# A change to a kernel

A Trainium2 kernel in Tile. Each change is traced through the code before it is run; then its result is given, and at the end why.

## The inputs

From the reference program:

~~~python
kernel_name = 'mk_conv_preact_d2_conv_nchw256_f8a961'
def setup_inputs(seed: int = 0):
    np.random.seed(seed)
    _w = jnp.asarray
    def _rec_inputs():
        import jax
        import jax.numpy as jnp
        _gk = jax.random.key(seed)
        x = -0.0002928 + 1 * jax.random.normal(jax.random.fold_in(_gk, 1), (4, 256, 64, 64), jnp.float32)
        return x
    x = _rec_inputs()
    def _L0_conv_setup():
        import jax, jax.numpy as jnp
        import numpy as np
        from jax import lax
        NUM_HEADS = 8
        HEAD_DIM = 32
        DIM = NUM_HEADS * HEAD_DIM
        SR = 2
        B, H, W = (4, 64, 64)
        key = jax.random.key(seed)
        ks = jax.random.split(key, 6)
        x = jax.random.normal(ks[0], (B, DIM, H, W), dtype=jnp.float32)
        Wq = jax.random.normal(ks[1], (DIM, DIM), dtype=jnp.float32) * (1.0 / np.sqrt(DIM))
        Wk = jax.random.normal(ks[2], (DIM, DIM, SR, SR), dtype=jnp.float32) * (1.0 / np.sqrt(DIM * SR * SR))
        Wv = jax.random.normal(ks[3], (DIM, DIM, SR, SR), dtype=jnp.float32) * (1.0 / np.sqrt(DIM * SR * SR))
        rel_h = jax.random.normal(ks[4], (1, NUM_HEADS, HEAD_DIM, 1, H // SR), dtype=jnp.float32)
        rel_w = jax.random.normal(ks[5], (1, NUM_HEADS, HEAD_DIM, W // SR, 1), dtype=jnp.float32)
        return {'x': x, 'Wq': Wq, 'Wk': Wk, 'Wv': Wv, 'rel_h': rel_h, 'rel_w': rel_w}
    _L0_conv_all = _L0_conv_setup()
    _L0_conv_in = {k: v for k, v in _L0_conv_all.items() if k in ('Wq', 'Wk', 'Wv', 'rel_h', 'rel_w', )}
    del _L0_conv_all
    def _L1_conv_setup():
        import jax, jax.numpy as jnp
        import numpy as np
        from jax import lax
        DIM = 256
        NUM_HEADS = 8
        AREA = 4
        HEAD_DIM = DIM // NUM_HEADS
        def _conv1x1(x, w, b):
            return jnp.einsum('bchw,oc->bohw', x, w) + b[None, :, None, None]
        def _dwconv7(x, w, b):
            y = lax.conv_general_dilated(x, w, window_strides=(1, 1), padding=[(3, 3), (3, 3)], dimension_numbers=('NCHW', 'OIHW', 'NCHW'), feature_group_count=x.shape[1])
            return y + b[None, :, None, None]
        key = jax.random.key(seed)
        ks = jax.random.split(key, 7)
        B, C, H, W = (4, DIM, 64, 64)
        x = jax.random.normal(ks[0], (B, C, H, W), dtype=jnp.float32)
        s = 0.02
        w_qkv = jax.random.normal(ks[1], (3 * C, C), dtype=jnp.float32) * s
        b_qkv = jnp.zeros((3 * C,), dtype=jnp.float32)
        w_pe = jax.random.normal(ks[2], (C, 1, 7, 7), dtype=jnp.float32) * s
        b_pe = jnp.zeros((C,), dtype=jnp.float32)
        w_proj = jax.random.normal(ks[3], (C, C), dtype=jnp.float32) * s
        b_proj = jnp.zeros((C,), dtype=jnp.float32)
        return {'x': x, 'w_qkv': w_qkv, 'b_qkv': b_qkv, 'w_pe': w_pe, 'b_pe': b_pe, 'w_proj': w_proj, 'b_proj': b_proj}
    _L1_conv_all = _L1_conv_setup()
    _L1_conv_in = {k: v for k, v in _L1_conv_all.items() if k in ('w_qkv', 'b_qkv', 'w_pe', 'b_pe', 'w_proj', 'b_proj', )}
    del _L1_conv_all
    return {
        "x": x,
        "L0_conv_Wq": _L0_conv_in["Wq"],
        "L0_conv_Wk": _L0_conv_in["Wk"],
        "L0_conv_Wv": _L0_conv_in["Wv"],
        "L0_conv_rel_h": _L0_conv_in["rel_h"],
        "L0_conv_rel_w": _L0_conv_in["rel_w"],
        "L1_conv_w_qkv": _L1_conv_in["w_qkv"],
        "L1_conv_b_qkv": _L1_conv_in["b_qkv"],
        "L1_conv_w_pe": _L1_conv_in["w_pe"],
        "L1_conv_b_pe": _L1_conv_in["b_pe"],
        "L1_conv_w_proj": _L1_conv_in["w_proj"],
        "L1_conv_b_proj": _L1_conv_in["b_proj"],
    }
~~~

## The kernel

This version passes the check below. Parts that the changes do not touch are left out, as marked.

~~~python
from collections import deque
from contextlib import ExitStack
import concourse.bass as bass
import concourse.tile as tile
from concourse import mybir
from concourse.masks import make_identity
from concourse._compat import with_exitstack
FP = mybir.dt.float32
I32 = mybir.dt.int32
AF = mybir.ActivationFunctionType
ALU = mybir.AluOpType
AX = mybir.AxisListType
P = 128
B, C, HH, WW = 4, 256, 64, 64
N = HH * WW
# ... lines 16 to 19 left out
RA = HH // NAREA
MK = 1024
NKT = MK // P
CH = 512
NCH = N // CH
RC = CH // WW
HALO = 3
# ... lines 27 to 39 left out
BLOCKS = [("A", b) for b in range(B)] + [("B", b) for b in range(B)]
UNITS = 2 * NCH
PHASES = -(-2 * len(BLOCKS) * UNITS * NKT // 3)
# ... lines 43 to 60 left out
):
# ... lines 62 to 69 left out
    xmid = [[dram.tile([P, CT, CH], FP, name=f"xmid_{b}_{c}") for c in range(NCH)] for b in range(B)]
    vala = [[dram.tile([4, HD, NH, 4 * TX, XT], FP, name=f"vala_{b}_{a}") for a in range(NAREA)] for b in range(B)]
    vals = [dram.tile([HH + 2 * HALO, TX, C, XT], FP, name=f"vals_{b}") for b in range(B)]
    conv = [dram.tile([C, HD, NY, WW // TX], FP, name=f"conv_{b}") for b in range(B)]
# ... lines 74 to 84 left out
    for c in range(NCH):
# ... lines 86 to 141 left out
    def at(g, j, f):
        g, j = g + int(j // NKT), int(j % NKT)
        plan.setdefault((g, j), []).append(f)
    side, quick, quick_at = deque(), deque(), [-9]
    now, last = [-1], len(BLOCKS) * UNITS * NKT
    phase = [0]
    upcoming, held = [], []
    def task(parts, f, *args, due, ready=None):
        side.append([parts, f(*args), False, ready, due * NKT])
    def task_at(step, parts, f, *args, due, ready=None, lag=1):
        expected = [step * 2 // 3 + 1 + lag, parts]
        upcoming.append(expected)
        def give():
            upcoming.remove(expected)
            task(parts, f, *args, due=due, ready=ready)
        at(0, step, give)
# ... lines 158 to 187 left out
    def pressure():
        total, most = 0, 0.0
        for parts, _, started, ready, due in sorted(side, key=lambda t: t[4]):
            if started or ready is None or ready():
                total += parts
                most = max(most, total / max((due - now[0]) / 1.5 - 1, 1))
# ... lines 194 to 243 left out
    def stats_of(key):
        if key not in stats:
            stats[key] = pool.tile([P, CT, NCH, 6], FP, tag="st", name=f"st_{key[0]}{key[1]}", bufs=2)
# ... lines 247 to 251 left out
    def plan_norm(key, g, j):
# ... lines 253 to 287 left out
        if key == ("A", 0):
            at(g - 1, 0, lambda: keep_busy(44))
        at(g, j, aggregate)
        at(g, j + (2 if g >= 0 else 1), lambda: soon(lambda: quietly(means, 4)))
        at(g, j + (6 if g >= 0 else 3), lambda: soon(lambda: quietly(variances, 10)))
# ... lines 293 to 313 left out
            accs[g] = pool.tile([P, 4, CH], FP, tag="acc", name="acc", bufs=2)
        return accs[g]
    def pair_of(h):
        return slice(2 * (h % 2), 2 * (h % 2) + 2)
    def acc_half(g, u):
        return acc_of(g).rearrange("p (l b) (u n) -> p u b l n", l=2, u=2)[:, u]
    def parts_of(f):
        full, half = (3 * f + 1) // 2, (3 * f // 2 + 1, 0) if f % 2 == 0 else (3 * f // 2, 1)
        return (full if full < last else None), (half if half[0] < last else None)
    def score_product(out, s, h, cols):
        g, j = divmod(s, NKT)
        rows, unit = slice(HD * h, HD * h + HD), units[g]
        return [
            T.matmul(
                out[n : n + WIDE], lhsT=unit[2]()[rows, unit[0], j * P + n : j * P + n + WIDE],
                rhs=unit[1]()[rows, cols], start=True, stop=True,
            )
            for n in range(0, P, WIDE)
        ]
    def scores(f):
        full, half = parts_of(f)
        a, b, c = [ps_banks(n, "s") for n in ((0, 1, 2) if f % 2 == 0 else (0, 2, 1))]
        every = slice(0, CH)
        def half_product(h):
            u = half[1]
            return score_product(
                c[:, h // 2, HC * (h % 2) : HC * (h % 2) + HC], half[0], h, slice(HC * u, HC * u + HC)
            )
        if half is not None:
            for h in (1, 3):
                for first in half_product(h):
                    first.then_inc(in_bank, 1)
                    tc.add_to_no_dep_group(f"first_{f}", first.ins)
                    tc.no_tile_sem_insts.add(first.ins.name)
                    bank_count[0] += 1
        for h in (0, 2, 1, 3):
            score_product((a, b)[h % 2][:, h // 2, :], full, h, every)
        if half is not None:
            second = [product for h in (0, 2) for product in half_product(h)]
            second[0].wait_op(in_bank, bank_count[0], "sem-ge")
            tc.declare_fence(second[0].ins, group=f"first_{f}")
        def exp_full(n):
            g, j = divmod(full, NKT)
            if j == 0:
                p = acc_of(g)[:, pair_of(n), :]
            else:
                p = pool.tile([P, 2, CH], FP, tag="p", name="p", bufs=PB)
            made_p[full, n] = p
            S.activation(p, (a, b)[n], AF.Exp, scale=SCALE)
        def exp_half():
            if half is None:
                return
            (g, j), u = divmod(half[0], NKT), half[1]
            if j == 0:
                p = acc_half(g, u)
            else:
                p = pool.tile([P, 2, CH], FP, tag="p", name="p", bufs=PB).rearrange("p b (l n) -> p b l n", l=2)
            made_p[half[0], 2 + u] = p
            S.activation(p, c.rearrange("p b (l n) -> p b l n", l=2), AF.Exp, scale=SCALE)
        return [lambda: exp_full(0), lambda: exp_full(1), exp_half]
    def weighted(s, av, u=None):
        g, j = divmod(s, NKT)
        unit, v = units[g], units[g][3]()
        for h in range(4):
            if u is None:
                out, rhs = av[HD * h : HD * h + HD, :], made_p[s, h % 2][:, h // 2, :]
            else:
                out = av[HD * h : HD * h + HD, HC * u : HC * u + HC]
                rhs = made_p[s, 2 + u][:, h // 2, h % 2, :]
            T.matmul(
                out, lhsT=v[:, j, unit[0] * P + HD * h : unit[0] * P + HD * h + HD], rhs=rhs,
                start=(j == 0 and not u), stop=(j == NKT - 1), skip_group_check=True,
            )
    def add_up(s, n):
        g = s // NKT
        p, acc = made_p[s, n], acc_of(g)
        to = acc[:, pair_of(n), :] if n < 2 else acc_half(g, n - 2)
        V.tensor_add(to, to, p)
    def divisors(g, *extra):
        dens[g] = ps_side("den") if g < len(units) - 1 else ps_banks(2, "den")[:, 0, :]
# ... lines 394 to 400 stand in the diff
                    dens[g][HD * h : HD * h + HD, :], lhsT=ones, rhs=p(h),
                    start=(n == 0), stop=(n == len(sets) - 1),
                )
    def divide(g, unit):
        den_sb = pool.tile([P, CH], FP, tag="cout", name="den_sb", bufs=2)
        few = pool.tile([P, 2, CH // HD], FP, tag="few", name="few", bufs=2)
        S.copy(den_sb, dens.pop(g))
        G.dma_start(few[:, 0, :], den_sb[0:P:HD, :].rearrange("h (q n) -> h q n", n=CH // HD))
        made = {}
        def reciprocals():
            rb = made["rb"] = pool.tile([P, CH], FP, tag="rb", name="rb", bufs=1)
            recs = dram.tile([4, CH], FP, tag="recs", name=f"recs_{g}", bufs=4)
            V.reciprocal(few[:, 1, :], few[:, 0, :])
            V.tensor_reduce(sums[:, :, g], few, AX.X, ALU.add)
            G.dma_start(recs.rearrange("h (q n) -> (h q) n", n=CH // HD), few[:, 1, :])
            for h in range(4):
                G.dma_start(rb[HD * h : HD * h + HD, :], recs[h : h + 1, :].to_broadcast([HD, CH]))
        def multiply():
            V.tensor_mul(unit[4]()[:, unit[0], :], avs.pop(g), made["rb"])
        end = len(units) - 1 - g
        at(*((g + 2, 0) if end > 2 else (g + 1, 6 if end == 2 else 5)), reciprocals)
# ... lines 422 to 428 stand in the diff
        return atts[key]
    def plan_a(b, u, prep):
        key = ("A", b)
        early = prep - (5 if b == 1 else 8 if b else 0)
        areas = {}
        seen = {}
        def look(c):
            seen[c] = first[c] if b == 0 else load_chunk(b, c, "xs")
        def add_stats(c, t):
            V.bn_stats(out=stats_of(key)[:, t, c, :], in_=seen[c][:, t, :])
        taps, fetched = {}, {}
        def load(a):
            fetched["a", a] = phase[0] if now[0] >= 0 else -4
            areas[a] = [first[2 * a + half] if b == 0 else load_chunk(b, 2 * a + half, "xa") for half in range(2)]
        def make_taps(a, n):
            t, i, half = n // 4, n // 2 % 2, n % 2
            if n == 0:
                h = pool.tile([P, CT, TA], FP, tag="h", name=f"taps_{b}_{a}", bufs=3)
                taps[a] = h.rearrange("p t (u w n) -> p t u w n", u=2, w=2)
            normalize(
                key,
                taps[a][:, t, i, :, P * half : P * half + P].rearrange("p w (i j) -> p w i j", j=32),
                areas[a][half].rearrange("p t (i u j w) -> p t u w i j", u=2, w=2, j=32)[:, t, i], t,
                b == 0 and a == 0 and half == 1,
            )
            if n == 7:
                areas.pop(a)
        def make_k(a, qd):
            if "k" not in taps:
                taps["k"] = k_tile(key)
            settle(("taps", b, a))
            k, ps = taps["k"], ps_side(f"k0ps_{b}_{a}_{qd}")[:, :256]
            for n in range(8):
                t, i, w = n // 4, n // 2 % 2, n % 2
                product(
                    ps, lhsT=wk0_sb[:, t, 2 * i + w, qd * P : (qd + 1) * P], rhs=taps[a][:, t, i, w],
                    start=(n == 0), stop=(n == 7),
                )
                if n % 2 and n < 7:
                    yield
            S.copy(k[:, qd, a * 256 : (a + 1) * 256], ps)
            rows = k[:, qd, a * 256 : (a + 1) * 256].rearrange("p (i j) -> p i j", j=32)
            V.tensor_add(rows, rows, relh_sb[:, qd : qd + 1, :].to_broadcast([P, 8, 32]))
            V.tensor_add(rows, rows, relw_sb[:, qd, 8 * a : 8 * a + 8].unsqueeze(2).to_broadcast([P, 8, 32]))
            if a == NAREA - 1:
                ks["A", b, qd] = k
        def make_v(a, m):
            if "v" not in taps:
                taps["v"] = v_tile(key)
            settle(("taps", b, a))
            v, ps = taps["v"], ps_side(f"v0ps_{b}_{a}_{m}")[:, :C]
            for n in range(8):
                t, i, w = n // 4, n // 2 % 2, n % 2
                product(
                    ps, lhsT=taps[a][:, t, i, w, m * P : (m + 1) * P], rhs=wv0_sb[:, t, 2 * i + w, :],
                    start=(n == 0), stop=(n == 7),
                )
                if n % 2 and n < 7:
                    yield
            S.copy(v[:, 2 * a + m, :], ps)
            if a == NAREA - 1 and m == 1:
                vs[key] = v
        for c in range(NCH):
            at(early + c // 2, 4 * (c % 2), lambda c=c: look(c))
            for t in range(CT):
                lag = (5 + 2 * t if b == 1 else 8 + 2 * t if b else 3)
                at(early + c // 2, 4 * (c % 2) + lag, lambda c=c, t=t: add_stats(c, t))
        plan_norm(key, early + (5 if b > 1 else 4), 3 if b > 1 else 4 if b else 1)
        for a in range(NAREA):
            g = prep + (1 + 3.6 * a if b == 1 else 0.05 + 3.7 * a if b else 6 + 2.2 * a)
            at(0, int(NKT * (g - 2.4)), lambda a=a: load(a))
            for n in range(8):
                at(0, (max(int(NKT * (g - 1.9)), 3) if b else int(NKT * (g - 1.6))) + n, lambda a=a, n=n: later(("taps", b, a), lambda: make_taps(a, n), after(key, fetched["a", a] + 4)))
            for n in range(2):
                if b == 0 and a and n:
                    held.append((4, make_k, a, n))
                else:
                    task_at(int(NKT * (g + 0.6 * n)), 4, make_k, a, n, due=min(g + 3.7, u) if a < 3 or not n else u + 0.3, ready=normed("taps", b, a))
                task_at(
                    int(NKT * (g + 0.6 * n + 1.2)), 4, make_v, a, n, due=min(g + 4.2, u - 0.2), ready=normed("taps", b, a)
# ... lines 509 to 534 left out
        def store_chunk(c):
            xc = xcs.pop(c)
            for t in range(CT):
                V.bn_stats(out=stats_of(("B", b))[:, t, c, :], in_=xc[:, t, :])
            nc.sync.dma_start(xmid[b][c], xc)
        for c in range(NCH):
            g = u + 2 * c
            at(g - 3, 4, lambda c=c: fetch(c))
            for t in range(CT):
                at(g - 2, 1 + 2 * t, lambda c=c, t=t: later(
                    ("hq", b, c), lambda: norm_chunk(c, t), after(key, fetched["q", c] + 5), True
                ))
            for qd in range(2):
                task_at(NKT * (g - 2) + 4, 2, make_q, c, qd, due=g - 0.3, ready=normed("hq", b, c))
            at(g + 3, 0, lambda c=c: load_residual(c))
            at(g + 4, 1, lambda c=c: add_residual(c))
            at(g + 4, 2, lambda c=c: store_chunk(c))
# ... lines 552 to 561 left out
    def plan_b(b, u):
        key = ("B", b)
# ... lines 564 to 572 left out
        def make_k(a, qd, half):
            settle(("hs", b, a))
            if qd == 0 and half == 0:
                kvs["k"] = k_tile(("B", b, a))
# ... lines 577 to 588 left out
            if qd == 1 and half == 1:
                ks["B", b, a] = k
# ... lines 591 to 593 left out
        def make_v(a, n):
            if n == 0:
                kvs["v"] = v_tile(("B", b, a))
# ... lines 597 to 601 left out
            if n == 3:
                vs["B", b, a] = v
        def make_q(c, qd):
# ... lines 605 to 617 left out
            if qd == 1:
                qs["B", b, c] = q
        for a in range(NAREA):
            g = u + 4 * a
            at(g - 6, 3, lambda a=a: load(a))
            for t in range(CT):
                at(g - 5, 2 + 3 * t, lambda a=a, t=t: later(("hs", b, a), lambda: norm(a, t), after(key, since[a] + 6), True))
            for n in range(4):
                task_at(
                    NKT * (g - 4) + 1 + 4 * n, 2, make_k, a, n // 2, n % 2, due=g - 0.4, ready=normed("hs", b, a)
                )
            for n in range(4):
                at(g - 4, 3 + 2 * n, lambda a=a, n=n: load_v(a, n))
                at(g - 2, 1 + 2 * n, lambda a=a, n=n: make_v(a, n))
        for c in range(NCH):
            for qd in range(2):
                task_at(
                    NKT * (u + 2 * c - 2) + 1, 2, make_q, c, qd, due=u + 2 * c - 0.5, ready=normed("hs", b, c // 2)
# ... lines 636 to 641 left out
            need(convolved, b)
            if t == 0:
                rest[c] = chunk_tile(f"cv_{b}_{c}")
            cv = rest[c]
            for y in range(c * RC, (c + 1) * RC):
                n, r = y // TY, TY - 1 - y % TY
                nc.sync.dma_start(
                    cv[:, t, :].rearrange("p (f r x) -> p r f x", f=TX, r=RC)[:, y - c * RC],
                    conv[b][t * P : (t + 1) * P, r * TX : (r + 1) * TX, n, :],
                )
        def by_column(a):
            return a.rearrange("p (f q) -> p q f", f=TX)
        def add_conv(c):
            cv, att = rest[c], atts["B", b, c]
            for t in range(CT):
                V.scalar_tensor_tensor(
                    by_column(cv[:, t, :]), by_column(cv[:, t, :]), bpe_sb[:, t : t + 1],
                    att[:, t, :].rearrange("p (q f) -> p q f", f=TX), ALU.add, ALU.add,
                )
        def project(c, to):
            cv, ps = rest[c], ps_side(f"ops_{b}_{c}_{to}")
            for t in range(CT):
                product(
                    ps, lhsT=wp_sb[:, t, to * P : (to + 1) * P], rhs=cv[:, t, :], start=(t == 0), stop=(t == CT - 1)
                )
                if t == 0:
                    yield
            xm = made_x[c]
            x_to = xm[:, to, :].rearrange("p (q f) -> p q f", f=TX)
            V.scalar_tensor_tensor(x_to, by_column(ps), bproj_sb[:, to : to + 1], x_to, ALU.add, ALU.add)
            if to == 1:
                rest.pop(c)
                nc.sync.dma_start(ov[b][:, :, c * CH : (c + 1) * CH], made_x.pop(c))
        whole = {}
        def shift_last(c):
            x = whole[c] = chunk_tile(f"x_{b}_{c}")[:, 0, :]
            S.activation(
                x.rearrange("p (q f) -> p q f", f=TX), by_column(rest[c][:, 1, :]), AF.Identity, bias=bpe_sb[:, 1:2]
            )
        def add_last(c):
            att = atts["B", b, c][:, 0, :].rearrange("p (q f) -> p q f", f=TX)
            V.scalar_tensor_tensor(att, by_column(rest[c][:, 0, :]), bpe_sb[:, 0:1], att, ALU.add, ALU.add)
        def project_last(c):
            xm, att, unit = made_x[c], att_of(("B", b, c)), len(units) - 1
            den, av = dens.pop(unit), avs.pop(unit)
            ps = [ps_banks(n, f"ops{n}")[:, 0, :] for n in range(CT)]
            rb = pool.tile([P, CH], FP, tag="p", name="rb", bufs=PB)
            halves, every = [slice(0, HC), slice(HC, CH)], slice(0, CH)
            terms = [(1, whole[c], every), (1, att[:, 1, :HC], halves[0])]
            terms += [(0, att[:, 0, :], every), (1, att[:, 1, HC:], halves[1])]
            for n, (t, rhs, cols) in enumerate(terms):
                if n % 2:
                    V.reciprocal(rb[:, cols], den[:, cols])
                    V.tensor_mul(rhs, av[:, cols], rb[:, cols])
                elif n:
                    to_multiply.pop()()
                    add_last(c)
                for to in range(CT):
                    for i in range(4):
                        rows = slice(HD * i, HD * i + HD)
                        T.matmul(
                            ps[to][rows, cols], lhsT=wp_sb[:, t, to * P + HD * i : to * P + HD * i + HD], rhs=rhs,
                            start=(n == 0), stop=(n > 1), skip_group_check=True,
                        )
            unused = pool.tile([P, 2, CH], FP, tag="p", name="unused", bufs=PB)
            for n, row in enumerate((den, rb)):
                S.activation(unused[:, n, :], row, AF.Copy, accum_out=sums[:, n, unit:])
            for cols in halves:
                for to in range(CT):
                    V.scalar_tensor_tensor(
                        xm[:, to, cols], ps[to][:, cols], bproj_sb[:, to : to + 1], xm[:, to, cols], ALU.add, ALU.add
                    )
                    nc.sync.dma_start(
                        ov[b][:, to, c * CH + cols.start : c * CH + cols.stop], xm[:, to, cols]
                    )
            within = pool.tile([P, 2 * len(units)], FP, tag="p", name="within", bufs=PB)
            V.tensor_scalar(within, sums.rearrange("p k g -> p (k g)"), LIMIT, None, ALU.is_le)
            least = pool.tile([P, 1], FP, tag="least", name="least", bufs=1)
            V.tensor_reduce(least, within, AX.X, ALU.min)
            count = ps_side("count")[0:1, 0:1]
# ... lines 722 to 728 stand in the diff
                at(g - 2, 4, lambda c=c: load_residual(c))
                at(g - 2, 7, lambda c=c: shift_last(c))
                at(g - 1, 3, lambda c=c: project_last(c))
                continue
            for t in range(CT):
                at(g - 2, 5 + 3 * t, lambda c=c, t=t: load_rest(c, t))
            at(g - 1, 6, lambda c=c: load_residual(c))
            at(g, j, lambda c=c: add_conv(c))
            for to in range(CT):
# ... lines 738 to 744 stand in the diff
                n % 2,
                lambda n=n: need(qs, ("B", b, n // 2))[:, n % 2, :],
                lambda n=n: need(ks, ("B", b, n // 4)),
                lambda n=n: need(vs, ("B", b, n // 4)),
                lambda n=n: att_of(("B", b, n // 2)),
            )
            for n in range(UNITS)
        ]
    def plan_zeros(g):
        def zeros():
            width = vals[0][0].rearrange("f c x -> (f c x)").shape[0] // P
            zero = pool.tile([P, max(3 * width, BY * BX * C // P)], FP, tag="rows", name="zero", bufs=2)
            V.memset(zero, 0.0)
            flat = bands.rearrange("k y x c -> (k y x c)").rearrange("(p n) -> p n", p=P)
            nc.sync.dma_start(flat, zero[:, : flat.shape[1]])
            for b in range(B):
                for lo, hi in ((0, HALO), (HALO + HH, HH + 2 * HALO)):
                    nc.sync.dma_start(
                        vals[b][lo:hi].rearrange("r f c x -> (r f c x)").rearrange("(p n) -> p n", p=P),
                        zero[:, : (hi - lo) * width],
                    )
        def taps():
            tap = pool.tile([NTAP, C], FP, tag="cout", name="tap", bufs=2)
            nc.sync.dma_start(tap, wpe.rearrange("c k -> k c"))
            for n in range(7):
                nc.sync.dma_start(
                    bands[:, TY - 1 : TY + 6, TX + 5 - n, :].rearrange("k y c -> y k c"),
                    tap[n : n + 43 : 7, :].rearrange("y (k c) -> y k c", c=TC),
                )
        made = {}
        def matrices(k, dcs):
            if k not in made:
                made[k] = pool.tile([NP, 2, TY, TX * TC], FP, tag="band", name=f"made_{k}", bufs=2)
            band = made[k]
            for dc in dcs:
                p = NP // 2 * (dc // 2 % 2) + dc % 2
                nc.sync.dma_start(
                    band[p : p + 2 * (TY + 6) - 1 : 2, dc // 4],
                    bass.AP(
                        tensor=bands.tensor, offset=bands.offset + (k * BY * BX + TX + 5 - dc) * TC,
                        ap=[[BX * TC, TY + 6], [BX * TC, TY], [1, TX * TC]],
                    ),
                )
        def keep(k):
            nc.sync.dma_start(mats[k], made.pop(k))
        at(g, 0, zeros)
        at(g, 4, taps)
        for k in range(C // TC):
            for n in range(TX + 6):
                at(g + 1, 6 * k + n, lambda k=k, n=n: matrices(k, [n]))
            at(g + 1, 6 * k + 11, lambda k=k: keep(k))
    stored, convolved, written = {}, {}, [-9, -9]
    def plan_values(b, c, start):
        made = {}
        def load():
            made["at"] = phase[0]
            made["h"] = chunk_tile(f"hv_{b}_{c}")
            nc.sync.dma_start(made["h"], xmid[b][c])
        def norm(t):
            normalize(("B", b), made["h"][:, t, :], made["h"][:, t, :], t)
        def values(t):
            vout = pool.tile([P, RC, TX, XT], FP, tag="vout", name=f"vout_{b}_{c}_{t}", bufs=2)
            written.append(phase[0])
            V.memset(vout[:, :, :, 0], 0.0)
            V.memset(vout[:, :, :, 1 + WW // TX :], 0.0)
            settle(("hv", b, c))
            h = made["h"]
            ps = ps_side(f"vals_ps_{b}_{c}_{t}")
            for tt in range(CT):
                product(
                    ps, lhsT=wqkv_sb[:, tt, 2, t * P : (t + 1) * P], rhs=h[:, tt, :],
                    start=(tt == 0), stop=(tt == CT - 1),
                )
                if tt == 0:
                    yield
            S.activation(
                vout[:, :, :, 1 : 1 + WW // TX], ps.rearrange("p (r x f) -> p r f x", r=RC, f=TX), AF.Identity,
                bias=bqkv_sb[:, 2, t : t + 1],
            )
            for n in range(2):
# ... lines 825 to 838 left out
        at(0, when - 5, load)
        for t in range(CT):
            at(0, when + 5 + t, lambda t=t: later(("hv", b, c), lambda: norm(t), after(("B", b), made["at"] + 6), True))
        for t in range(CT):
            task_at(
                when + 7, 2, values, t, due=start + 4,
                ready=lambda: written[-2] + 4 <= phase[0] and normed("hv", b, c)(), lag=1 + 4 * t,
            )
    loaded, begun_conv = {}, set()
    shares = deque((b, k) for b in range(B) for k in range(C // TC))
    def load_share():
# ... lines 850 to 854 left out
        for c in range(NCH):
# ... lines 856 to 880 left out
        ps = ps_side(f"conv_ps_{b}_{n}")
        for k in range(2):
            band, xs, _ = loaded.pop((b, 2 * n + k))
            for i in range(2):
                for half in range(2):
                    for m in range(4):
                        T.matmul(
                            ps[HD * m : HD * m + HD, (2 * k + i) * size : (2 * k + i + 1) * size].rearrange(
                                "p (y x) -> p y x", y=NY
                            ),
                            lhsT=band[:, half].rearrange("p y (x c) -> p (y x) c", c=TC)[:, :, 4 * i + m],
                            rhs=xs[:, half, :, 4 * i + m, : WW // TX], start=(half == 0), stop=(half == 1),
                        )
            if k == 0:
                load_share()
                yield
        out = pool.tile([P, 4, size], FP, tag="cout", name=f"cout_{b}_{n}", bufs=2)
        S.copy(out.rearrange("p i y -> p (i y)"), ps)
        nc.sync.dma_start(
            conv[b][16 * n : 16 * n + 16].rearrange("(i c) m y x -> (c m) i (y x)", i=4), out
        )
        load_share()
        if n == C // 16 - 1:
            convolved[b] = True
        yield
    def plan_conv(b, n, start):
        when = int(start * NKT)
        if n == 0:
            at(0, when - 8, lambda: begun_conv.add(b))
        def chained():
            return all(k in loaded and loaded[k][2] + 6 <= phase[0] for k in ((b, 2 * n), (b, 2 * n + 1)))
        task_at(when, 2, convolve, b, n, due=start + 2.5, ready=chained, lag=5)
    units = []
    for i, (layer, b) in enumerate(BLOCKS):
        u = i * UNITS
        if layer == "A":
            units += plan_a(b, u, u - UNITS)
            plan_norm(("B", b), u + UNITS + 2, 3)
        else:
            units += plan_b(b, u)
    plan_zeros(2)
    for b in range(B):
        for c in range(NCH):
            plan_values(b, c, (18.4, 43.8, 52.2, 68.3)[b] + (1.7, 0.95, 1.4, 3.1)[b] * c)
        for n in range(C // 16):
            plan_conv(b, n, (33, 52, 71, 94)[b] + (1.17, 1.17, 1.2, 1.17)[b] * n)
    def do(g, j):
        for f in plan.pop((g, j), []):
            f()
    for g, j in sorted(k for k in plan if k[0] < 0):
        do(g, j)
        while side:
            advance()
    engines = mybir.EngineType
    ctx.enter_context(
        tc.manual_schedule(engines={engines.PE, engines.Activation, engines.DVE, engines.Pool, engines.SP})
    )
    final = len(units) - 1
    av_of, weights_left, sums_left, opened = {}, {}, {}, set()
    to_add, to_divide = deque(), deque()
    def accumulate(s, u):
        g = s // NKT
        if g not in weights_left:
            av_of[g] = psum.tile([P, CH], FP, tag=banks[0], name="av", bufs=1)
            weights_left[g] = 2 * NKT
        weighted(s, av_of[g], u)
        weights_left[g] -= 2 if u is None else 1
        if weights_left[g] <= 2 * (NKT - 1):
            opened.add(g)
    def evict(g, count=False):
        if weights_left[g] == 0 and g in av_of:
            if count:
                copies[0] += 1
                return
            avs[g] = pool.tile([P, CH], FP, tag="av", name="av_sb", bufs=2)
            S.copy(avs[g], av_of.pop(g))
    def add_ready():
        for _ in range(len(to_add)):
            s, n = to_add.popleft()
            g = s // NKT
# ... lines 961 to 967 stand in the diff
                to_divide.append(g)
    def side_parts(budget):
        if not side or not choose():
            return 0
        mine, done = side[0], 0
        while done < budget and side and side[0] is mine:
            advance()
            done += 1
        return done
    def boundary(parts):
        return next((n for n in range(1, len(parts)) if parts[n][0] // NKT != parts[0][0] // NKT), 0)
    for parts, g, *args in held:
        task(parts, g, *args, due=0.6)
    f = step = 0
    before, credit = [], 0.0
    while f < PHASES or before or plan or side or quick or norms_left or to_add or to_divide:
        now[0], phase[0] = step, f
        exps = scores(f) if f < PHASES else [lambda: None] * 3
        mine = []
        if f < PHASES:
            full, half = parts_of(f)
            mine = sorted(([half] if half else []) + [(full, None)], key=lambda b: b[0])
        due = bool(to_divide)
        exps[0]()
        add_ready()
        due = bool(to_divide) if f >= PHASES else due
        exps[1]()
        cut = boundary(before)
        for s, u in before[:cut]:
            accumulate(s, u)
        if cut:
            copies[0] += 1
        _, rate = pressure()
        parts = done_den = 0
        wanted = credit + max(min(supply(), 2.0), min(rate, 2.0))
        bare = cut and not begun() and not due and f < PHASES and rate <= 1.5 and (wanted < 0.8 or not choose())
        if cut and not bare:
            evict(before[0][0] // NKT)
        exps[2]()
        if bare:
            evict(before[0][0] // NKT)
            banks.reverse()
            credit = min(wanted, 0.5)
        elif due and not begun():
# ... lines 1012 to 1018 stand in the diff
            quick.popleft()()
            quick_at[0] = f
        else:
            if rate > 2:
                parts = side_parts(4)
            elif rate > 1.5 or due or f >= PHASES or wanted >= (0.8 if cut else 1.5):
                parts = side_parts(2)
            elif begun() and side[0][0] % 2:
                parts = side_parts(1)
            elif boundary(mine):
                parts = side_parts(2) if wanted >= 0.9 else 0
            elif wanted >= 0.5 and not cut or begun():
                parts = side_parts(1)
            credit = max(-0.5, min(wanted - parts, 0.5))
        for s, u in before[cut:]:
            accumulate(s, u)
        add_ready()
        if f >= PHASES:
            side_parts(2)
        if quick and f >= PHASES:
            quick.popleft()()
        while step < -(-3 * (f + 1) // 2):
            do(*divmod(step, NKT))
            step += 1
        for _ in range(3):
            load_share()
        if before:
            evict(before[-1][0] // NKT, True)
        work = max(parts, done_den)
        force = f >= PHASES or f < 20 or pressure()[0] <= 4
        while norms_left and (force or busy(work, 0.75) <= 0.3 + 0.1 * len(norms_left)) and norm_next():
            copies[0] += 1
            force = f >= PHASES
        behind[0], copies[0] = min(busy(work), 0.4), 0
        if before:
            evict(before[-1][0] // NKT)
        before = mine
        to_add.extend((s, n) for s, u in mine for n in ((0, 1) if u is None else (2 + u,)))
        f += 1
class PairUnit:
    def __init__(self, group, qd, s):
        self.group, self.qd, self.s = group, qd, s
@with_exitstack
def general_path(
    ctx: ExitStack,
    tc: tile.TileContext,
    x: bass.AP,
    wq0: bass.AP,
    wk0: bass.AP,
    wv0: bass.AP,
    relh: bass.AP,
    relw: bass.AP,
    wqkv: bass.AP,
    bqkv: bass.AP,
    wpe: bass.AP,
    bpe: bass.AP,
    wproj: bass.AP,
    bproj: bass.AP,
    out: bass.AP,
):
    nc = tc.nc
    V, S, G, T = nc.vector, nc.scalar, nc.gpsimd, nc.tensor
    const = ctx.enter_context(tc.tile_pool(name="gconst", bufs=1))
    pool = ctx.enter_context(tc.tile_pool(name="gwork", bufs=1))
    psum = ctx.enter_context(tc.tile_pool(name="gpsum", bufs=1, space=bass.MemoryType.PSUM))
    xv = x.rearrange("b (t p) n -> b p t n", p=P)
    ov = out.rearrange("b (t p) n -> b p t n", p=P)
    def load_x(b):
        tiles = []
        for a in range(NAREA):
            xt = pool.tile([P, CT, TA], FP, tag="x", name=f"x_{a}", bufs=5)
            nc.sync.dma_start(xt, xv[bass.ds(b, 1)].rearrange("o p t n -> p (o t) n")[:, :, a * TA : (a + 1) * TA])
            tiles.append(xt)
        return tiles
    wq0_sb = const.tile([P, CT, C], FP, name="wq0_sb")
    wk0_sb = const.tile([P, CT, 4, C], FP, name="wk0_sb")
    wv0_sb = const.tile([P, CT, 4, C], FP, name="wv0_sb")
    wqkv_sb = const.tile([P, CT, 3, C], FP, name="wqkv_sb")
    wp_sb = const.tile([P, CT, C], FP, name="wp_sb")
    S.dma_start(wk0_sb, wk0.rearrange("(t p) k o -> p t k o", p=P))
# ... lines 1099 to 1384 left out
    def layer1(b, xs, st):
# ... lines 1386 to 1424 left out
        def make_pad(a, t):
# ... lines 1426 to 1429 left out
            for lo in range(r0, r1, 8):
# ... lines 1431 to 1439 left out
                at = lo - (a * RA - HALO)
                S.activation(
                    pad[:, at : at + hi - lo, HALO : HALO + WW],
# ... lines 1443 to 1465 left out
        def finish(a, half):
# ... lines 1467 to 1471 left out
            for to in range(CT):
                ps = ps_small(f"ops_{a}_{half}_{to}")
                for t in range(CT):
                    T.matmul(
                        ps, lhsT=wp_sb[:, t, to * P : (to + 1) * P], rhs=accs[a, t][:, cols],
                        start=(t == 0), stop=(t == CT - 1),
                    )
                V.scalar_tensor_tensor(
                    o[:, to, :], ps, bproj_sb[:, to : to + 1], xs[a][:, to, cols], ALU.add, ALU.add
# ... lines 1481 to 1521 left out
    with tc.For_i(0, B, 1) as b:
# ... lines 1523 to 1537 left out
):
# ... lines 1539 to 1541 left out
    given = {
        "x": np.asarray(x).reshape(B, C, N),
# ... lines 1544 to 1561 left out
    args.append(nc.dram_tensor("out_0", (B, C, N), FP, kind="ExternalOutput").ap())
# ... lines 1563 to 1565 left out
    return np.asarray(r.results[0]["out_0"]).reshape(B, C, HH, WW)
~~~

## The check

Each version is built for the chip and then run in the instruction-level simulator with its race detector on. The run must end, and the outputs must be finite and agree with the reference within bounds. A version can fail by a data race, a semaphore race, a deadlock, NaN or inf, wrong values, a read of memory that it has not written, or a refusal by the build. The simulator fills memory that was never written with NaN and refuses most reads of bytes that still belong to an earlier tile. Tile gives a tile its slot at its first write; tiles of one tag take their slots in the order in which the code first writes them, while other ready work may be reordered; a deadlock over slots is found when the kernel is built.

## Change 1, to the kernel above

~~~diff
--- before.py
+++ after.py
@@ -394,7 +394,7 @@
         acc = accs.pop(g)
         sets = [lambda h: acc[:, 2 * (h % 2) + h // 2, :]] + [lambda h, s=s: made_p[s, h % 2][:, h // 2, :] for s in extra]
         if extra:
-            sets[:2] = sets[1::-1]
+            sets[:3] = sets[1:3] + sets[:1]
         for n, p in enumerate(sets):
             for h in range(4):
                 T.matmul(
@@ -422,7 +422,7 @@
         if end == 1:
             to_multiply.append(multiply)
         else:
-            at(g + 2, 7 if end > 5 else 6 if end > 2 else 1, multiply)
+            at(g + 2, 7 if end > 5 else 6 if end > 2 else 3, multiply)
     def att_of(key):
         if key not in atts:
             atts[key] = pool.tile([P, CT, CH], FP, tag="att", name="att_" + "_".join(map(str, key)), bufs=1)
@@ -722,7 +722,7 @@
             T.matmul(count, lhsT=least, rhs=ones[:, 0:1], start=True, stop=True)
             V.tensor_scalar(bad, count, -1.0, float(P), ALU.mult, ALU.add)
         for c in range(NCH):
-            g, j = (u + 2 * c + 4, 1) if b < B - 1 or c < NCH - 2 else (u + 2 * c + 3, 2)
+            g, j = (u + 2 * c + 4, 1) if b < B - 1 or c < NCH - 2 else (u + 2 * c + 3, 4)
             if b == B - 1 and c == NCH - 1:
                 for t in range(CT):
                     at(g - 2, 2 + t, lambda c=c, t=t: load_rest(c, t))
@@ -738,7 +738,7 @@
                 late = b == B - 1 and c == NCH - 2
                 task_at(
                     NKT * g + j + (0 if late else 2), 2, project, c, to,
-                    due=g + (2.2 if b < B - 1 else 0.6 + 0.3 * to if late else 3), lag=0,
+                    due=g + (2.2 if b < B - 1 else 0.9 + 0.1 * to if late else 3 if c < NCH - 3 else 1.8), lag=0,
                 )
         return [
             (
@@ -961,7 +961,7 @@
             if s % NKT and g not in opened:
                 to_add.append((s, n))
                 continue
-            if s % NKT and s < last - 2:
+            if s % NKT and s not in (last - 4, last - 2, last - 1):
                 add_up(s, n)
             sums_left[g] = sums_left.get(g, 2 * NKT) - 1
             if sums_left[g] == 0:
@@ -1012,7 +1012,7 @@
             done_den = 1
             copies[0] += 1
             g = to_divide.popleft()
-            divisors(g, *([last - 2, last - 1] if g == final else []))
+            divisors(g, *([last - 4, last - 2, last - 1] if g == final else []))
             if g < final:
                 divide(g, units[g])
         elif quick and not begun() and not cut and f < PHASES and f > quick_at[0] + 2:
~~~

### Trace

1. The hunks, in order.
   - `divisors`: the order of `sets` when `extra` is given; PSUM bank 2 ("den") and tag "p" reads.
   - `divide`: `multiply` moves from j=1 to j=3 where `end` is 2; tags "rb", "av", "att".
   - `plan_b`: the start of the c=NCH-2 chunk of the last batch moves from j=2 to j=4.
   - The `project` due dates change for the last chunks; chunk tiles and side PSUM.
   - `add_ready`: `add_up` is skipped for last-4 as well, and no longer for anything else new.
   - The final call: `extra` gains last-4; tag "p" lifetimes.

2. Constants: N=4096, NCH=8, UNITS=16, NKT=8, so `last` = 8·16·8 = 1024 and PHASES = ceil(2048/3) = 683. `final` is 127, covering steps 1016 to 1023.

3. Is step 1020 a full step, so that `made_p[1020, 0]` and `[1020, 1]` exist? `parts_of(680)` gives full=(2041)//2=1020 and half=(1021,0). f=681 gives full=1022, half=(1021,1). f=682 gives full=1023, and (1024,0) is dropped. The keys for 1020, 1022 and 1023 come from `exp_full`; 1021 alone has keys 2 and 3. Every lookup `made_p[s, h % 2]` therefore names a written tile of shape [P,2,CH].

4. Is each probability counted once? The new test skips 1020, 1022 and 1023. Step 1021 was below `last - 2` before and is still added through `acc_half`. Step 1016 starts `acc`. `sums_left` is decremented on the skipped path too, starting from 16 and reaching zero after 1023. Nothing is lost or doubled.

5. The rotation: `sets` is [acc, 1020, 1022, 1023]; `sets[1:3] + sets[:1]` gives [1020, 1022, acc, 1023]. Length stays 4, the lambdas bind `s=s`, `start` falls on n=0 and `stop` on n=3. The four h write separate 32-partition groups, so each group's start clears only its own quadrant's bits, as the Trainium skill's PSUM page describes. The sum is the same one in another order.

6. Do the "p" tiles held longer starve the tag? In order: 1020_0, 1020_1, 1021 first half, 1022_0, 1022_1, 1021 second half, 1023_0, 1023_1. The divisors for 127 come at f=683, after both 1023 exps are issued. The first half of 1021 is consumed by weights and sums in f=681. When the code comes to 1023_1, seven tiles still have reads to come in code order (two of 1020, two of 1022, the second half of 1021, two of 1023). An ordinary phase already keeps six live: three from f and three from f+1 before `accumulate`. The value of PB is in left-out lines; with too few slots this could be a slot deadlock at build. The printed code does not settle it.

7. `multiply` for g=125: `reciprocals` at (126,6) and `multiply` at (127,3). The single "rb" slot is next wanted by g=126 at (127,5), after the move. `avs[125]` and `avs[126]` fill the two "av" slots; `avs[127]` is written after step 1023, past step 1019. No cycle arises.

8. Does `add_conv(6)` still follow that multiply? With u=112, c=6 starts at (127,4), step 1020; the multiply is at step 1019. Unit 125 is the second half of chunk 6, so `att` is complete. The old pair was j=1 then j=2, so the two moves match.

9. `project(6, to)` is given at step 1020 with lag 0, after `add_conv` because that was appended first at the same step. Due dates become 127.9 and 128.0. c=5 starts at g=126, and due 127.8 merely pulls it earlier. Chunk tiles for c=7 are taken at steps 1018, 1020 and 1023 while `rest[6]` may live slightly longer; the `chunk_tile` count is left out.

10. Can `project_last` at (128,3) run before `dens[127]` exists? It is step 1027, done in f=684. At f=683 `due` is true; an unfinished side task lets `side_parts(2)` finish it, and f=684 then has another chance before `do`. A two-part project leaves at most one part begun, so `dens.pop` has its key. Later "p" tiles (`rb`, `unused`, `within`) follow those reads.

11. Weighing: arithmetic, indices and ordering close. The riskiest access is the late read of `made_p[1020, n]`, whose key is closed by `made_p[full, n] = p`, while its slot depends on the unseen PB. The consistent shifts favour a pass; the alternative is a slot deadlock found at build.

Verdict before the run: it passes the check (chance of passing: 69 in 100).

### Result

The version passed the check. It also gave the right result on a Trainium2 chip.

## Why change 1 passed

A near version read memory that it had not written, or went out of bounds:

~~~text
RuntimeError: Attempt to read data for sbuf tensor att_B_3_6_38374 (id: 3338) accessed memory that's potentially conflicting with
  - att_B_3_5_37877 (line 428, id: 3295)
~~~

From that version to this one:

~~~diff
--- before.py
+++ after.py
@@ -723,5 +723,5 @@
             V.tensor_scalar(bad, count, -1.0, float(P), ALU.mult, ALU.add)
         for c in range(NCH):
-            g, j = (u + 2 * c + 4, 1) if b < B - 1 or c < NCH - 2 else (u + 2 * c + 3, 3)
+            g, j = (u + 2 * c + 4, 1) if b < B - 1 or c < NCH - 2 else (u + 2 * c + 3, 4)
             if b == B - 1 and c == NCH - 1:
                 for t in range(CT):
@@ -739,5 +739,5 @@
                 task_at(
                     NKT * g + j + (0 if late else 2), 2, project, c, to,
-                    due=g + (2.2 if b < B - 1 else 0.8 + 0.1 * to if late else 3), lag=0,
+                    due=g + (2.2 if b < B - 1 else 0.9 + 0.1 * to if late else 3 if c < NCH - 3 else 1.8), lag=0,
                 )
         return [
~~~

The tightest place is the handover of `att_B_3_6`, whose `t` halves are written by the `multiply` of units 124 and 125 and read by `add_conv(6)`. For unit 125 `end` is 2, so `multiply` goes to `at(g + 2, ... 3, multiply)`: slot (127,3), step 1019. `add_conv(6)` now goes to `u + 2 * c + 3`, j=4: step 1020, one step after the last write.

The near version had j=3 there, so both callbacks shared slot (127,3). `at` appends to a list that `do` runs in order. `plan_b` appended `add_conv` while planning; `divide` appends `multiply` only during the main loop. The read was thus issued first, while unit 125 had not written `att[:, 1, :]`.

Tag "att" has `bufs=1`, so those bytes still belonged to the previous chunk. The message says so: reading `att_B_3_6_38374` met `att_B_3_5_37877`. The changed due dates rank and, through `pressure`, pace the side tasks; they leave the order within slot (127,3) alone, and `project` reads `cv`, not `att`. The deciding rule is the code's append order, with the simulator's refusal shown by the message.

The trace in hindsight. The forecast was right. Step 8 decided it: multiply at 1019, `add_conv(6)` at 1020, unit 125 as the second half of chunk 6, all correct on recount. It did not mention that an equal j would run `add_conv` first, which is what the near version shows. Step 6 rested on the unprinted PB and step 9 on the unprinted `chunk_tile` count; the pass settles both doubts for this build, since no slot deadlock arose. The seven "p" tiles with reads to come in code order, `due` 127.8 for c=5 and step 1027 in f=684 recount correctly.

To carry over. When a planned consumer and a producer registered later at run time are moved in a step-indexed schedule, check that the consumer's step is strictly later: in the same slot, the callback appended first runs first.
